# Pre-norm block-softmax attention followed by a routed mixture-of-experts feed-forward

A Trainium2 kernel in raw Bass, and a series of changes to it. Each change is traced through the code, then its result is given.

Eight batches run as a software pipeline: each engine walks its own order string, a fill, a `Fori` of two trips with two steps each, and a drain. The tensor engine makes projections, scores and expert products in PSUM; ACT splits operands and evaluates `Exp` and `Tanh`; Pool and the vector engine do statistics, splitting, normalising and gating; SP moves data. Attention takes a softmax inside each block of 32 keys, with the key values and a column of ones kept per block in `VB`, and adds the normalised block results. Buffers such as `VB`, `PT`, `th`, `gsil`, `ups` and `hid` come in pairs indexed by batch or unit parity. Most handovers are semaphore counts that `Seq.times` or `Seq.pairs` computes from the batch and the unit.

## The inputs

The reference program's inputs, by name, type and shape:

~~~text
L0_attn_hidden_states: float32 [8, 256, 256]
L0_attn_Wq: float32 [256, 256]
L0_attn_Wk: float32 [256, 256]
L0_attn_Wv: float32 [256, 256]
L0_attn_Wo: float32 [256, 256]
L0_ffn_router_gate: float32 [8, 256]
L0_ffn_expert_gate_up: float32 [8, 256, 256]
L0_ffn_expert_down: float32 [8, 128, 256]
~~~

## The kernel

This version passes the check below. Parts that the changes do not touch are left out, as marked.

~~~python
from contextlib import ExitStack
import concourse.bass as bass
from concourse import mybir
ALU = mybir.AluOpType
ACT = mybir.ActivationFunctionType
AX = mybir.AxisListType
F32 = mybir.dt.float32
F32R = mybir.dt.float32r
BF16 = mybir.dt.bfloat16
P = 128
NB = 8
S = 256
TT = S // P
H = 256
KT = H // P
NH = 16
HD = H // NH
BS = 32
NBLK = S // BS
BPT = P // BS
NE = 8
NI = 128
EPS = 1e-5
SCALE = 0.25
MASKED = -1.0e30
FLOOR = 1.0e-30
Q_PART = [0, 1, 2, 0, 1, 0]
K_PART = [0, 0, 0, 1, 1, 2]
NPART = 3
DOT_ROWS = len(Q_PART) * HD
MAX_ROWS = NBLK * NPART
STACK = DOT_ROWS + MAX_ROWS
NC_ = BPT + NBLK
SC = NC_ * BS
VW = HD + 1
PW = BPT * VW
CONSTS = 224
TRIPS = 2
SP_ORDER = (
# ... lines 40 to 44 left out
ACT_ORDER = (
# ... lines 46 to 49 left out
    "x2S1 xS4 lS1 ex2.4-5 qS4 top1 kS4 sS1 ex2.6 bS1.0 th1.0-1 bS1.1 th1.2 hs1.0 bS1.2 ex2.7 bS1.3 "
    "th1.3 mS3 hs1.1-2 th1.4 hs1.3 th1.5 hs1.4 vS4 hs1.5 th1.6 ex3.0-1 oS2 hs1.6 th1.7 hs1.7 ex3.2-3",
    "x2S5 lS5 top5 ex6.4-5 sS5 bS5.0 ex6.6 th5.0 bS5.1 mS7 bS5.2 hs5.0 ex6.7 th5.1-2 ex7.0 th5.3 oS6 "
    "hs5.1 bS5.3 ex7.1 hs5.2-3 th5.4-6 ex7.2 th5.7 x2S6 lS6 ex7.3 hs5.4 top6 hs5.5 ex7.4-5 sS6 ex7.6 "
    "hs5.6 bS6.0 th6.0 hs5.7 bS6.1 ex7.7 bS6.2 th6.1-2 bS6.3 th6.3 hs6.0 oS7 hs6.1-2 th6.4 hs6.3 "
    "th6.5-6 hs6.4-5 th6.7 x2S7 hs6.6-7 lS7 top7 sS7 bS7.0-1 th7.0-1 hs7.0 th7.2 hs7.1 th7.3 bS7.2 "
    "hs7.2 bS7.3 th7.4 hs7.3 th7.5 hs7.4-5 th7.6-7 hs7.6-7",
)
POOL_ORDER = (
    "ln0 z0 ln1 qP0 kP0 ln2 qP1 kP1 ms0 qP2 ln3 kP2 ms1 res0 qP3 top0 kP3 hp0.0-1 ms2 hl0.0-1 hp0.2-3 "
    "hl0.2-3 hp0.4 hl0.4 hp0.5-6 hl0.5 hp0.7 hl0.6-7 res1",
    "ln4 top1 qP4 kP4 hp1.0 ms3 hp1.1 hl1.0 hp1.2 hl1.1 hp1.3 hl1.2 hp1.4 hl1.3 hp1.5 hl1.4 hp1.6 hl1.5 "
    "hp1.7 hl1.6-7 res2",
    "top5 ms7 hp5.0-1 hl5.0-1 hp5.2-3 res6 hl5.2 hp5.4 hl5.3 hp5.5 hl5.4 hp5.6 top6 hl5.5-6 hp5.7 hl5.7 "
    "hp6.0-1 hl6.0 hp6.2 hl6.1-2 hp6.3-4 hl6.3 res7 hp6.5 hl6.4-5 hp6.6-7 hl6.6-7 top7 hp7.0-1 hl7.0-1 "
    "hp7.2-3 hl7.2-3 hp7.4-5 hl7.4-5 hp7.6-7 hl7.6-7",
)
DVE_ORDER = (
    "ln0 nx0 w0.0-1 xS0 ln1 qS0 kS0 nx1 xS1 w0.2-3 ln2 qS1 nx2 xS2 w0.4 kS1 am0.0-7 w0.5 ln3 w0.6 qS2 "
    "kS2 am1.0-6 w0.7 am1.7 nx3 o0.0 w0.8 o0.1-7 w0.9-10 oS0 o1.0 res0 o1.1 nm0 xS3 o1.2 x2S0 am2.0 qS3 "
    "am2.1 top0 am2.2 kS3 am2.3 o1.3 am2.4 w0.11 am2.5 gd0.0 w0.12 am2.6 gd0.1 am2.7 gd0.2 o1.4 gd0.3 "
    "o1.5-6 gd0.4 w0.13 am3.0 gd0.5 o1.7 am3.1 w0.14 gd0.6 am3.2 oS1 o2.0 gd0.7",
    "am3.3 res1 ln4 am3.4 nm1 nx4 dx0.0 x2S1 o2.1 xS4 o2.2 top1 qS4 dx0.1 o2.3 kS4 am3.5 o2.4 am3.6 "
    "gd1.0 am3.7 gd1.1 o2.5 gd1.2 o2.6 gd1.3 o2.7 gd1.4 am4.0 gd1.5 am4.1 gd1.6 am4.2 oS2 o3.0 gd1.7",
# ... lines 74 to 77 left out
PE_ORDER = (
# ... lines 79 to 92 left out
SHARED = ("oT", "dn", "wo", "xT", "q", "k", "x2T", "rt", "lt", "sT", "sb", "gu", "mT", "v")
PER = {"A": 8, "B": 8, "PV": 8, "dn": 2, "gu": 8, "sb": 4}
class Seq:
    def __init__(self, trip, base):
        self.trip, self.base = trip, base
    def times(self, n, plus=0):
        fixed = n * self.base + plus
        return fixed if self.trip is None else self.trip * (2 * n) + fixed
    def pairs(self, n, plus=0):
        fixed = n * (self.base // 2) + plus
        return fixed if self.trip is None else self.trip * n + fixed
    @property
    def parity(self):
        return self.base % 2
    def minus(self, n):
        return Seq(self.trip, self.base - n)
def wait(eng, sem, value):
    if isinstance(value, int) and value <= 0:
        return
    eng.wait_ge(sem, value)
def units(text):
    for word in text.split():
        name, _, index = word.partition(".")
        first, _, last = (index or "0").partition("-")
        for k in range(int(first), int(last or first) + 1):
            yield name[:-1], int(name[-1]), k
def walk(eng, order):
    fill, steady, drain = order
    for stage, b, k in units(fill):
        yield stage, Seq(None, b), k
    with eng.Fori(0, TRIPS) as trip:
        for step in range(2):
            for stage, b, k in units(steady):
                yield stage, Seq(trip, b + step), k
    for stage, b, k in units(drain):
        yield stage, Seq(None, b), k
# ... lines 129 to 143 left out
BANK, BEFORE = shared_banks()
def preln_block_attention_moe(nc, x, wqkv, wo, wr, wgu, wdn, consts, tables, blocks, selc, out, parts_d, max_d):
    with ExitStack() as ctx:
        def sb(name, shape, dt):
            return ctx.enter_context(nc.sbuf_tensor(name, shape, dt))
        def pb(name):
            return ctx.enter_context(nc.psum_tensor(name, [P, 512], F32))
        def sem(name):
            return ctx.enter_context(nc.semaphore(name))
        wqkv_h, wqkv_l = (sb(f"wqkv_{n}", [P, KT, 3 * H], F32R) for n in "hl")
        wo_h, wo_l = (sb(f"wo_{n}", [P, KT, H], F32R) for n in "hl")
        wgu_h, wgu_l = (sb(f"wgu_{n}", [P, NE, KT, 2, NI], F32R) for n in "hl")
        wdn_h, wdn_l = (sb(f"wdn_{n}", [P, NE, H], F32R) for n in "hl")
        wr_sb = sb("wr_sb", [P, KT, NE], F32)
        wr_parts = sb("wr_parts", [P, KT, 2, NE], F32R)
        raw = [sb(f"raw{n}", [P, 3 * H], F32) for n in range(2)]
        cst = sb("cst", [P, CONSTS], F32)
        ident_f = cst[:, 0:P]
        norm = cst[:, P + NC_:P + NC_ + TT]
        before = cst[:, 152:216].rearrange("p (a b) -> p a b", a=NE)
        add_parts = cst[0:2 * NE, 216:CONSTS]
        tables_b = sb("tables_b", [P, 3, P], BF16)
        ident_b, mask_a, mask_b = (tables_b[:, n, :] for n in range(3))
        sel = sb("sel", [MAX_ROWS, NE, P], BF16)
        minus_half = sb("minus_half", [P, TT], F32)
        x_sb = sb("x_sb", [P, TT, H], F32)
        stats = [sb(f"stats{n}", [P, TT, 6], F32) for n in range(2)]
        mv = [sb(f"mv{n}", [P, TT, 2], F32) for n in range(2)]
# ... lines 172 to 176 left out
        rest = [sb(f"rest{n}", [P, KT, S], F32) for n in range(2)]
        QS = [sb(f"QS{n}", [STACK, NH, S], BF16) for n in range(2)]
        KS = [sb(f"KS{n}", [STACK, NH, S], BF16) for n in range(2)]
        VB = [sb(f"VB{n}", [P, TT, NH, PW], F32) for n in range(2)]
        nmax = sb("nmax", [P, 16, NH], F32)
        mpart = sb("mpart", [P, NPART, 16 * NH], BF16)
        mrest = sb("mrest", [P, 16 * NH], F32)
        mt_sb = sb("mt_sb", [P, NPART, S], BF16)
        PT = [sb(f"PT{n}", [P, 2, SC], F32) for n in range(2)]
        linv = sb("linv", [P, 2, NC_], F32)
        oblk = sb("oblk", [P, 2, HD, NC_], F32)
        o_sb = sb("o_sb", [P, TT, H], F32)
        ot_h, ot_l = (sb(f"ot_{n}", [P, KT, S], F32R) for n in "hl")
        xres = sb("xres", [P, TT, H], F32)
        x1 = [sb(f"x1{n}", [P, TT, H], F32) for n in range(2)]
        xn2 = sb("xn2", [P, TT, H], F32)
        x2_h, x2_l = (sb(f"x2_{n}", [P, KT, S], F32R) for n in "hl")
        lparts = sb("lparts", [2 * NE, S], F32)
        logit = sb("logit", [P, TT, NE], F32)
        lmax = sb("lmax", [P, TT], F32)
# ... lines 197 to 215 left out
        SA = [pb(f"SA{n}") for n in range(2)]
        SB = [pb(f"SB{n}") for n in range(2)]
        PO = [pb(f"PO{n}") for n in range(2)]
        X = [pb(f"X{n}") for n in range(2)]
# ... lines 220 to 234 left out
        hi_copied = {s: sem(f"{s}_hi") for s in ("xT", "oT", "x2T", "q", "k")}
        rest_done, mid_done, low_done = sem("rest_done"), sem("mid_done"), sem("low_done")
        parts_stored = sem("parts_stored")
        stack_loaded = [sem(f"stack_loaded{n}") for n in range(2)]
        a_ready, a_max = sem("a_ready"), sem("a_max")
        m_high, m_rest, m_mid, m_low = sem("m_high"), sem("m_rest"), sem("m_mid"), sem("m_low")
        m_stored, m_loaded = sem("m_stored"), sem("m_loaded")
        b_ready, exp_done = sem("b_ready"), sem("exp_done")
        pv_ready, pv_drained = sem("pv_ready"), sem("pv_drained")
        inv_done, o_done = sem("inv_done"), sem("o_done")
        lmax_done, ldiff_done, lexp_done = sem("lmax_done"), sem("ldiff_done"), sem("lexp_done")
        cmp_done, tied_done, beats_done, rank_done = sem("cmp_done"), sem("tied_done"), sem("beats_done"), sem("rank_done")
        picked_done, psumm_done, pinv_done, score_done = sem("picked_done"), sem("psumm_done"), sem("pinv_done"), sem("score_done")
        s_high, s_rest, s_mid, s_low = sem("s_high"), sem("s_rest"), sem("s_mid"), sem("s_low")
        tanh_done, act_done, hid_done, hid_hi, hid_lo = sem("tanh_done"), sem("act_done"), sem("hid_done"), sem("hid_hi"), sem("hid_lo")
        out_stored = [sem(f"out_stored{n}") for n in range(2)]
        chunks = []
        for kt in range(KT):
            chunks.append((wqkv[:, kt, :], 3 * H, wqkv_h[:, kt, :], wqkv_l[:, kt, :]))
        N_QKV = len(chunks)
        chunks.append((wo.rearrange("p k n -> p (k n)"), KT * H,
                       wo_h[:, :, :].rearrange("p k n -> p (k n)"), wo_l[:, :, :].rearrange("p k n -> p (k n)")))
        N_WO = len(chunks)
# ... lines 258 to 260 left out
        N_GU = len(chunks)
# ... lines 262 to 264 left out
        N_DN = len(chunks)
# ... lines 266 to 268 left out
        def stand_alone(eng):
            eng.sem_inc(waits_met, 1)
        def row(t, b):
            return t[bass.ds(b.times(1), 1)].rearrange("a p t h -> (a p) t h") if b.trip is not None else t[b.base]
        def x_bank(product, b, k=0):
            return X[BANK[product, b.base, k]]
        @block.sync
        def _(sp):
            def load_chunk(n):
                if n >= 2:
                    sp.wait_ge(lo_split, n - 1)
                sp.dma_start(raw[n % 2][:, 0:chunks[n][1]], chunks[n][0]).then_inc(raw_loaded[n % 2], 16)
            sp.dma_start(x_sb[:, :, :], x_v[0]).then_inc(x_loaded, 16)
            sp.sem_inc(out_stored[1], 1)
            sp.dma_start(cst[:, :], consts).then_inc(consts_loaded, 16)
            load_chunk(0)
            load_chunk(1)
# ... lines 286 to 291 left out
            for stage, b, k in walk(sp, SP_ORDER):
                if stage == "w":
                    load_chunk(k + 2)
                if stage == "xload":
                    wait(sp, xn_done, b.times(TT))
                    stand_alone(sp)
                    sp.dma_start(x_sb[:, :, :], row(x_v, b)).then_inc(x_loaded, 16)
                if stage == "xres":
                    wait(sp, x1_done, b.times(TT))
                    stand_alone(sp)
                    sp.dma_start(xres[:, :, :], row(x_v, b)).then_inc(xres_loaded, 16)
                if stage in ("qP", "kP"):
# ... lines 304 to 306 left out
                    if n == 0 and not (b.trip is None and b.base < 2):
                        wait(sp, stack_loaded[b.parity], b.pairs(16 * 12))
                        stand_alone(sp)
                    sp.dma_start(parts_d[b.parity, n].rearrange("(t q) p s -> q t (p s)", q=P),
# ... lines 311 to 340 left out
        def _(act):
            def split_hi(n):
                act.wait_ge(raw_loaded[n % 2], 16 * (n // 2 + 1))
                nc.scalar.copy(chunks[n][2], raw[n % 2][:, 0:chunks[n][1]]).then_inc(hi_split, 1)
            for stage, b, k in walk(act, ACT_ORDER):
                if stage == "w":
                    split_hi(k)
                if stage == "w" and k == 1:
                    act.wait_ge(wr_loaded, 16)
                    nc.scalar.copy(wr_parts[:, :, 0, :], wr_sb[:, :, :]).then_inc(wr_split, 1)
                if stage in ("xS", "oS", "x2S"):
# ... lines 352 to 354 left out
                    reader, n = {"xT": ("v", 1), "oT": ("wo", 1), "x2T": ("gu", NE)}[product]
                    act.wait_ge(ready[product], b.times(1, 1))
                    wait(act, ready[reader], b.times(n))
                    nc.scalar.copy(hi[:, :, :], bank[:, :].rearrange("p (k s) -> p k s", k=KT))\
                        .then_inc(hi_copied[product], 1)
                if stage in ("qS", "kS"):
                    product, n = ("q", 0) if stage == "qS" else ("k", 1)
                    bank = x_bank(product, b)
                    act.wait_ge(ready[product], b.times(1, 1))
                    wait(act, parts_stored, b.times(16 * 2))
                    nc.scalar.copy(parts[:, n, :, 0, :], bank[:, :].rearrange("p (k s) -> p k s", k=KT))\
                        .then_inc(hi_copied[product], 1)
                if stage == "vS":
                    bank = x_bank("v", b)
                    act.wait_ge(ready["v"], b.times(1, 1))
                    if b.trip is None and b.base < 2:
                        act.wait_ge(v_cleared, (BPT + 2) * (b.base + 1))
                    else:
                        act.wait_ge(pv_ready, b.times(8, -8))
                    for j in range(BPT):
                        q = slice(BS * j, BS * (j + 1))
                        dst = VB[b.parity][q, :, :, VW * j:VW * j + HD]
                        src = bank[q, :].rearrange("p (t h d) -> p t h d", t=TT, h=NH)
                        last = nc.scalar.copy(dst, src)
                    last.then_inc(drained["v"], 1)
                if stage == "mS":
                    bank = x_bank("mT", b)[:, :].bitcast(BF16)
                    act.wait_ge(ready["mT"], b.times(1, 1))
                    wait(act, m_stored, b.times(16))
                    nc.scalar.copy(mt_sb[:, :, :], bank[:, 0:NPART * S].rearrange("p (a s) -> p a s", a=NPART))\
                        .then_inc(drained["mT"], 1)
                if stage == "ex":
                    if k >= 2 or not (b.trip is None and b.base == 0):
                        act.wait_ge(pv_ready, b.times(8, k - 1))
                    for h in (2 * k, 2 * k + 1):
                        act.wait_ge(b_ready, b.times(NH, h + 1))
                        nc.scalar.activation(PT[k % 2][:, h % 2, :], SB[h % 2][:, 0:SC], ACT.Exp, scale=SCALE)\
                            .then_inc(exp_done, 1)
                if stage == "lS":
                    bank = x_bank("rt", b)
                    act.wait_ge(ready["rt"], b.times(1, 1))
                    wait(act, ready["lt"], b.times(1))
                    nc.scalar.copy(lparts[:, :], bank[0:2 * NE, 0:S]).then_inc(drained["rt"], 1)
                if stage == "top":
                    act.wait_ge(ldiff_done, b.times(1, 1))
                    wait(act, picked_done, b.times(1))
                    nc.scalar.activation(lexp[:, :, :], ldiff[:, :, :], ACT.Exp).then_inc(lexp_done, 1)
                if stage == "sS":
                    bank = x_bank("sT", b)[:, :].bitcast(BF16)
                    act.wait_ge(ready["sT"], b.times(1, 1))
                    wait(act, ready["sb"], b.times(4))
                    nc.scalar.copy(st_sb[:, :], bank[0:MAX_ROWS, 0:S]).then_inc(drained["sT"], 1)
                if stage == "bS":
                    bank = x_bank("sb", b, k)
                    act.wait_ge(ready["sb"], b.times(4, k + 1))
                    if not (b.trip is None and b.base == 0):
                        act.wait_ge(drained["gu"], b.times(NE, 2 * k + 2 - NE))
                    nc.scalar.copy(sbc[:, 2 * k:2 * k + 2, :], bank[:, :].rearrange("p (e s) -> p e s", e=2))\
                        .then_inc(drained["sb"], 1)
                if stage == "th":
                    bank = x_bank("gu", b, k)
                    act.wait_ge(ready["gu"], b.times(NE, k + 1))
                    if k >= 2 or not (b.trip is None and b.base == 0):
                        act.wait_ge(drained["gu"], b.times(NE, k - 1))
                    nc.scalar.activation(th[k % 2][:, :], bank[:, 0:S], ACT.Tanh, scale=0.5).then_inc(tanh_done, 1)
                if stage == "hs":
                    act.wait_ge(hid_done, b.times(NE, k + 1))
                    wait(act, ready["dn"], b.times(TT))
                    nc.scalar.copy(hid_h[:, k, :], hid[k % 2][:, :]).then_inc(hid_hi, 1)
        @block.gpsimd
        def _(pool):
            nc.gpsimd.memset(minus_half[:, :], -0.5).then_inc(half_set, 1)
            nc.gpsimd.memset(nmax[:, NC_:16, :], 0.0).then_inc(half_set, 1)
            pool.wait_ge(half_set, 2)
            for stage, b, k in walk(pool, POOL_ORDER):
                if stage == "z":
                    for n in range(2):
                        if n:
                            pool.wait_ge(v_cleared, n * (BPT + 2))
                        nc.gpsimd.memset(VB[n][:, :, :, :], 0.0).then_inc(v_cleared, 1)
                        pool.wait_ge(v_cleared, n * (BPT + 2) + 1)
                        sums = VB[n][:, :, :, :].rearrange("p t h (j v) -> p (t h j) v", v=VW)
                        nc.gpsimd.memset(sums[:, :, HD], FLOOR).then_inc(v_cleared, 1)
                        for j in range(BPT):
                            pool.wait_ge(v_cleared, n * (BPT + 2) + 2 + j)
                            nc.gpsimd.memset(VB[n][BS * j:BS * (j + 1), :, :, VW * j + HD:VW * (j + 1)], 1.0)\
                                .then_inc(v_cleared, 1)
                    pool.wait_ge(v_cleared, 2 * (BPT + 2))
                if stage in ("ln", "res"):
                    n = 0 if stage == "ln" else 1
                    pool.wait_ge(mv_done[n], b.times(TT, TT))
                    wait(pool, xn2_done if n else xn_done, b.times(TT))
                    stand_alone(pool)
                    nc.gpsimd.tensor_scalar(veps[n][:, :], mv[n][:, :, 1], EPS, None, ALU.add)\
                        .then_inc(veps_done[n], 1)
                    pool.wait_ge(veps_done[n], b.times(1, 1))
                    nc.gpsimd.tensor_tensor(rstd[n][:, :], veps[n][:, :], minus_half[:, :], ALU.pow)\
                        .then_inc(rstd_done[n], 1)
                if stage in ("qP", "kP"):
                    n = 0 if stage == "qP" else 1
                    pool.wait_ge(rest_done, b.times(2, n + 1))
                    wait(pool, parts_stored, b.times(16 * 2))
                    stand_alone(pool)
                    nc.gpsimd.tensor_copy(parts[:, n, :, 1, :], rest[n][:, :, :]).then_inc(mid_done, 1)
                    pool.wait_ge(mid_done, b.times(2, n + 1))
                    nc.gpsimd.tensor_tensor(parts[:, n, :, 2, :], rest[n][:, :, :], parts[:, n, :, 1, :],
                                            ALU.subtract).then_inc(low_done, 1)
                if stage == "ms":
                    m = nmax[:, :, :].rearrange("p c h -> p (c h)")
                    pool.wait_ge(a_max, b.times(NH, NH))
                    wait(pool, ready["mT"], b.times(1))
                    stand_alone(pool)
                    nc.gpsimd.tensor_copy(mpart[:, 0, :], m).then_inc(m_high, 1)
                    pool.wait_ge(m_high, b.times(1, 1))
                    nc.gpsimd.tensor_tensor(mrest[:, :], m, mpart[:, 0, :], ALU.subtract).then_inc(m_rest, 1)
                    pool.wait_ge(m_rest, b.times(1, 1))
                    stand_alone(pool)
                    nc.gpsimd.tensor_copy(mpart[:, 1, :], mrest[:, :]).then_inc(m_mid, 1)
                    pool.wait_ge(m_mid, b.times(1, 1))
                    nc.gpsimd.tensor_tensor(mpart[:, 2, :], mrest[:, :], mpart[:, 1, :], ALU.subtract)\
                        .then_inc(m_low, 1)
                if stage == "top":
                    pool.wait_ge(score_done, b.times(1, 1))
                    wait(pool, ready["sT"], b.times(1))
                    stand_alone(pool)
                    nc.gpsimd.tensor_copy(spart[:, :, 0, :], score[:, :, :]).then_inc(s_high, 1)
                    pool.wait_ge(s_high, b.times(1, 1))
                    nc.gpsimd.tensor_tensor(srest[:, :, :], score[:, :, :], spart[:, :, 0, :], ALU.subtract)\
                        .then_inc(s_rest, 1)
                    pool.wait_ge(s_rest, b.times(1, 1))
                    stand_alone(pool)
                    nc.gpsimd.tensor_copy(spart[:, :, 1, :], srest[:, :, :]).then_inc(s_mid, 1)
                    pool.wait_ge(s_mid, b.times(1, 1))
                    nc.gpsimd.tensor_tensor(spart[:, :, 2, :], srest[:, :, :], spart[:, :, 1, :], ALU.subtract)\
                        .then_inc(s_low, 1)
                if stage == "hp":
                    pool.wait_ge(act_done, b.times(NE, k + 1))
                    pool.wait_ge(drained["gu"], b.times(NE, k + 1))
                    if k >= 2 or not (b.trip is None and b.base == 0):
                        pool.wait_ge(hid_hi, b.times(NE, k - 1))
                        pool.wait_ge(hid_lo, b.times(NE, k - 1))
                    nc.gpsimd.tensor_tensor(hid[k % 2][:, :], gsil[k % 2][:, :], ups[k % 2][:, :], ALU.mult)\
                        .then_inc(hid_done, 1)
                if stage == "hl":
                    pool.wait_ge(hid_hi, b.times(NE, k + 1))
                    pool.wait_ge(hid_done, b.times(NE, k + 1))
                    wait(pool, ready["dn"], b.times(TT))
                    nc.gpsimd.tensor_tensor(hid_l[:, k, :], hid[k % 2][:, :], hid_h[:, k, :].bitcast(F32),
                                            ALU.subtract).then_inc(hid_lo, 1)
        @block.vector
        def _(dve):
            def split_lo(n):
                dve.wait_ge(hi_split, n + 1)
                dve.wait_ge(raw_loaded[n % 2], 16 * (n // 2 + 1))
                nc.vector.tensor_tensor(chunks[n][3], raw[n % 2][:, 0:chunks[n][1]], chunks[n][2].bitcast(F32),
                                        ALU.subtract).then_inc(lo_split, 1)
            def layernorm_stats(n, b, src):
                for t in range(TT):
                    nc.vector.bn_stats(stats[n][:, t, :], src[:, t, :]).then_inc(stats_done[n], 1)
                for t in range(TT):
                    dve.wait_ge(stats_done[n], b.times(TT, t + 1))
                    stand_alone(dve)
                    nc.vector.bn_aggr(mv[n][:, t, :], stats[n][:, t, :]).then_inc(mv_done[n], 1)
            def normalise(n, b, dst, src, done):
                dve.wait_ge(rstd_done[n], b.times(1, 1))
                for t in range(TT):
                    nc.vector.tensor_scalar(dst[:, t, :], src[:, t, :], mv[n][:, t, 0:1], rstd[n][:, t:t + 1],
                                            ALU.subtract, ALU.mult).then_inc(done, 1)
            for stage, b, k in walk(dve, DVE_ORDER):
                if stage == "w" and k == 2:
# ... lines 525 to 530 left out
                if stage == "nx":
                    wait(dve, ready["xT"], b.times(1))
                    normalise(0, b, xn, x_sb, xn_done)
                if stage == "w":
                    split_lo(k)
                if stage in ("xS", "oS", "x2S"):
# ... lines 537 to 540 left out
                    dve.wait_ge(hi_copied[product], b.times(1, 1))
                    wait(dve, ready[reader], b.times(n))
                    nc.vector.tensor_tensor(lo[:, :, :], bank[:, :].rearrange("p (k s) -> p k s", k=KT),
                                            hi[:, :, :].bitcast(F32), ALU.subtract).then_inc(drained[product], 1)
                if stage in ("qS", "kS"):
                    product, n = ("q", 0) if stage == "qS" else ("k", 1)
                    bank = x_bank(product, b)
                    dve.wait_ge(hi_copied[product], b.times(1, 1))
                    wait(dve, low_done, b.times(2))
                    nc.vector.tensor_tensor(rest[n][:, :, :], bank[:, :].rearrange("p (k s) -> p k s", k=KT),
                                            parts[:, n, :, 0, :], ALU.subtract)\
                        .then_inc(rest_done, 1)
                if stage == "am":
                    if k == 0:
                        wait(dve, m_low, b.times(1))
                    for h in (2 * k, 2 * k + 1):
                        dve.wait_ge(a_ready, b.times(NH, h + 1))
                        nc.vector.tensor_reduce(nmax[:, 0:NC_, h], SA[h % 2][:, 0:SC]
                                                .rearrange("p (c s) -> p c s", s=BS), AX.X, ALU.max, negate=True)\
                            .then_inc(a_max, 1)
                if stage == "o":
                    po = PO[k % 2][:, 0:2 * NC_ * VW].rearrange("p (h c v) -> p h c v", h=2, v=VW)
                    dve.wait_ge(pv_ready, b.times(8, k + 1))
                    wait(dve, pv_drained, b.times(8, k))
                    nc.vector.reciprocal(linv[:, :, :], po[:, :, :, HD]).then_inc(inv_done, 1)
                    dve.wait_ge(inv_done, b.times(8, k + 1))
                    wait(dve, o_done, b.times(16, 2 * k))
                    for h in range(2):
                        last = nc.vector.tensor_tensor(oblk[:, h, :, :].rearrange("p d c -> p c d"), po[:, h, :, 0:HD],
                                                linv[:, h, :].unsqueeze(2).to_broadcast([P, NC_, HD]), ALU.mult)
                    last.then_inc(pv_drained, 1)
                    dve.wait_ge(pv_drained, b.times(8, k + 1))
                    if k == 0:
                        wait(dve, ready["oT"], b.times(1))
                    for t, c in ((0, slice(NBLK, NC_)), (1, slice(0, NBLK))):
                        nc.vector.tensor_reduce(
                            o_sb[:, t, 2 * HD * k:2 * HD * (k + 1)].rearrange("p (h d) -> p h d", h=2),
                            oblk[:, :, :, c], AX.X, ALU.add).then_inc(o_done, 1)
                if stage == "res":
                    bank = x_bank("wo", b)
                    y = x1[b.parity]
                    dve.wait_ge(ready["wo"], b.times(1, 1))
                    dve.wait_ge(xres_loaded, b.times(16, 16))
                    if not (b.trip is None and b.base < 2):
                        dve.wait_ge(out_stored[b.parity], b.pairs(16 * TT, b.parity))
                    for t in range(TT):
                        nc.vector.scalar_tensor_tensor(out=y[:, t, :], in0=bank[:, H * t:H * (t + 1)],
                                                       scalar=norm[:, t:t + 1], in1=xres[:, t, :],
                                                       op0=ALU.mult, op1=ALU.add).then_inc(x1_done, 1)
                    dve.wait_ge(x1_done, b.times(TT, TT))
                    layernorm_stats(1, b, y)
                if stage == "nm":
                    wait(dve, ready["x2T"], b.times(1))
                    normalise(1, b, xn2, x1[b.parity], xn2_done)
                if stage == "top":
# ... lines 596 to 599 left out
                    dve.wait_ge(drained["lt"], b.times(1, 1))
                    nc.vector.tensor_reduce(lmax[:, :], logit[:, :, :], AX.X, ALU.max).then_inc(lmax_done, 1)
                    dve.wait_ge(lmax_done, b.times(1, 1))
                    wait(dve, lexp_done, b.times(1))
                    nc.vector.tensor_tensor(ldiff[:, :, :], logit[:, :, :],
                                            lmax[:, :].unsqueeze(2).to_broadcast([P, TT, NE]), ALU.subtract)\
                        .then_inc(ldiff_done, 1)
                    for t in range(TT):
                        mine = logit[:, t, :].unsqueeze(2).to_broadcast([P, NE, NE])
                        other = logit[:, t, :].unsqueeze(1).to_broadcast([P, NE, NE])
                        nc.vector.tensor_tensor(equal[:, t], other, mine, ALU.is_equal).then_inc(cmp_done, 1)
                        nc.vector.tensor_tensor(above[:, t], other, mine, ALU.is_gt).then_inc(cmp_done, 1)
                    dve.wait_ge(cmp_done, b.times(2 * TT, 2 * TT))
                    nc.vector.tensor_tensor(equal[:, :, :, :], equal[:, :, :, :],
# ... lines 614 to 618 left out
                    dve.wait_ge(beats_done, b.times(1, 1))
                    nc.vector.tensor_reduce(rank[:, :, :], beats[:, :, :, :], AX.X, ALU.add).then_inc(rank_done, 1)
                    dve.wait_ge(rank_done, b.times(1, 1))
                    dve.wait_ge(lexp_done, b.times(1, 1))
# ... lines 623 to 625 left out
                    dve.wait_ge(picked_done, b.times(1, 1))
                    nc.vector.tensor_reduce(psumm[:, :], picked[:, :, :], AX.X, ALU.add).then_inc(psumm_done, 1)
                    dve.wait_ge(psumm_done, b.times(1, 1))
                    wait(dve, s_low, b.times(1))
                    wait(dve, s_rest, b.times(1))
                    nc.vector.reciprocal(pinv[:, :], psumm[:, :]).then_inc(pinv_done, 1)
                    dve.wait_ge(pinv_done, b.times(1, 1))
                    nc.vector.tensor_tensor(score[:, :, :], picked[:, :, :],
                                            pinv[:, :].unsqueeze(2).to_broadcast([P, TT, NE]), ALU.mult)\
                        .then_inc(score_done, 1)
                if stage == "gd":
                    bank = x_bank("gu", b, k)
                    dve.wait_ge(tanh_done, b.times(NE, k + 1))
                    dve.wait_ge(drained["sb"], b.times(4, k // 2 + 1))
                    if k >= 2 or not (b.trip is None and b.base == 0):
                        dve.wait_ge(hid_done, b.times(NE, k - 1))
                    nc.vector.scalar_tensor_tensor(out=gsil[k % 2][:, :], in0=th[k % 2][:, :], scalar=1.0,
                                                   in1=bank[:, 0:S], op0=ALU.add, op1=ALU.mult).then_inc(act_done, 1)
                    last = nc.vector.scalar_tensor_tensor(out=ups[k % 2][:, :], in0=bank[:, S:2 * S], scalar=0.5,
                                                          in1=sbc[:, k, :], op0=ALU.mult, op1=ALU.mult)
                    last.then_inc(drained["gu"], 1)
                if stage == "dx":
                    bank = x_bank("dn", b, k)
                    dve.wait_ge(ready["dn"], b.times(TT, k + 1))
                    dve.wait_ge(x1_done, b.times(TT, TT))
                    nc.vector.tensor_tensor(x1[b.parity][:, k, :], bank[:, 0:H], x1[b.parity][:, k, :], ALU.add)\
# ... lines 652 to 654 left out
            def three_products(dst, lhs, rhs, ks, first, last):
                todo = [(k, p) for k in ks for p in ((0, 0), (0, 1), (1, 0))]
                for n, (k, (a, c)) in enumerate(todo):
                    ins = pe.matmul(dst, lhs(a, k), rhs(c, k), start=first and n == 0,
                                    stop=last and n == len(todo) - 1)
                return ins
# ... lines 661 to 803 left out
                    last = three_products(bank[:, 0:H], lambda a, e: (hid_h, hid_l)[a][:, e, P * k:P * (k + 1)],
                                          lambda a, e: (wdn_h, wdn_l)[a][:, e, :], range(NE), True, True)
                    last.then_inc(ready["dn"], 1)
def constants():
    import numpy as np
    c, tab = np.zeros((P, CONSTS), np.float32), np.zeros((P, 3 * P), np.float32)
    p = np.arange(P)
    c[:, 0:P] = np.eye(P)
    blk = p // BS
    for t in range(TT):
        c[:, P + NC_ + t] = 1.0 / (BPT * t + blk + 1 + 1e-6)
    e = np.arange(NE)
    c[:, 152:216] = (e[None, :] < e[:, None]).reshape(-1)[None, :]
    q, k = p[:, None], p[None, :]
    c[0:2 * NE, 216:CONSTS] = np.arange(2 * NE)[:, None] % NE == e[None, :]
    tab[:, 0:P] = np.eye(P)
    tab[:, P:2 * P] = np.where((q // BS == k // BS) & (k > q), MASKED, 0.0)
    tab[:, 2 * P:3 * P] = np.where(q > k, MASKED, 0.0)
    r = np.arange(MAX_ROWS)
# ... lines 823 to 827 left out
def kernel(L0_attn_hidden_states, L0_attn_Wq, L0_attn_Wk, L0_attn_Wv, L0_attn_Wo, L0_ffn_router_gate,
# ... lines 829 to 832 left out
    def on_partitions(w):
        return w.T.reshape(KT, P, -1).transpose(1, 0, 2)
# ... lines 835 to 845 left out
    args = {n: nc.dram_tensor(n, a.shape, F32, kind="ExternalInput").ap() for n, a in arrays.items()}
    args["out"] = nc.dram_tensor("out", (NB, S, H), F32, kind="ExternalOutput").ap()
    args["parts_d"] = nc.dram_tensor("parts_d", (2, 2, H, NPART, S), BF16, kind="Internal").ap()
    args["max_d"] = nc.dram_tensor("max_d", (NPART, NBLK, NH, S), BF16, kind="Internal").ap()
# ... lines 850 to 853 left out
~~~

## The check

Each version is built for the chip and then run in the instruction-level simulator with its race detector on. The run must end, and the outputs must be finite and agree with the reference within bounds. A version can fail by a data race (a PSUM bank conflict among them), a semaphore race, a deadlock, NaN or inf, wrong values, a read of memory that it has not written, or a refusal by the build. The simulator fills memory that was never written with NaN and refuses most reads of bytes that still belong to an earlier tile.

## Change 1, to the kernel above

~~~diff
--- before.py
+++ after.py
@@ -159,6 +159,7 @@
         raw = [sb(f"raw{n}", [P, 3 * H], F32) for n in range(2)]
         cst = sb("cst", [P, CONSTS], F32)
         ident_f = cst[:, 0:P]
+        excluded = cst[:, P:P + NC_]
         norm = cst[:, P + NC_:P + NC_ + TT]
         before = cst[:, 152:216].rearrange("p (a b) -> p a b", a=NE)
         add_parts = cst[0:2 * NE, 216:CONSTS]
@@ -183,8 +184,9 @@
         mrest = sb("mrest", [P, 16 * NH], F32)
         mt_sb = sb("mt_sb", [P, NPART, S], BF16)
         PT = [sb(f"PT{n}", [P, 2, SC], F32) for n in range(2)]
+        lsum = sb("lsum", [P, 2, NC_], F32)
         linv = sb("linv", [P, 2, NC_], F32)
-        oblk = sb("oblk", [P, 2, HD, NC_], F32)
+        oblk = sb("oblk", [P, 2, NC_, HD], F32)
         o_sb = sb("o_sb", [P, TT, H], F32)
         ot_h, ot_l = (sb(f"ot_{n}", [P, KT, S], F32R) for n in "hl")
         xres = sb("xres", [P, TT, H], F32)
@@ -241,7 +243,7 @@
         m_stored, m_loaded = sem("m_stored"), sem("m_loaded")
         b_ready, exp_done = sem("b_ready"), sem("exp_done")
         pv_ready, pv_drained = sem("pv_ready"), sem("pv_drained")
-        inv_done, o_done = sem("inv_done"), sem("o_done")
+        sum_done, inv_done, o_done = sem("sum_done"), sem("inv_done"), sem("o_done")
         lmax_done, ldiff_done, lexp_done = sem("lmax_done"), sem("ldiff_done"), sem("lexp_done")
         cmp_done, tied_done, beats_done, rank_done = sem("cmp_done"), sem("tied_done"), sem("beats_done"), sem("rank_done")
         picked_done, psumm_done, pinv_done, score_done = sem("picked_done"), sem("psumm_done"), sem("pinv_done"), sem("score_done")
@@ -368,7 +370,7 @@
                     bank = x_bank("v", b)
                     act.wait_ge(ready["v"], b.times(1, 1))
                     if b.trip is None and b.base < 2:
-                        act.wait_ge(v_cleared, (BPT + 2) * (b.base + 1))
+                        act.wait_ge(v_cleared, (BPT + 1) * (b.base + 1))
                     else:
                         act.wait_ge(pv_ready, b.times(8, -8))
                     for j in range(BPT):
@@ -430,16 +432,13 @@
                 if stage == "z":
                     for n in range(2):
                         if n:
-                            pool.wait_ge(v_cleared, n * (BPT + 2))
+                            pool.wait_ge(v_cleared, n * (BPT + 1))
                         nc.gpsimd.memset(VB[n][:, :, :, :], 0.0).then_inc(v_cleared, 1)
-                        pool.wait_ge(v_cleared, n * (BPT + 2) + 1)
-                        sums = VB[n][:, :, :, :].rearrange("p t h (j v) -> p (t h j) v", v=VW)
-                        nc.gpsimd.memset(sums[:, :, HD], FLOOR).then_inc(v_cleared, 1)
                         for j in range(BPT):
-                            pool.wait_ge(v_cleared, n * (BPT + 2) + 2 + j)
+                            pool.wait_ge(v_cleared, n * (BPT + 1) + 1 + j)
                             nc.gpsimd.memset(VB[n][BS * j:BS * (j + 1), :, :, VW * j + HD:VW * (j + 1)], 1.0)\
                                 .then_inc(v_cleared, 1)
-                    pool.wait_ge(v_cleared, 2 * (BPT + 2))
+                    pool.wait_ge(v_cleared, 2 * (BPT + 1))
                 if stage in ("ln", "res"):
                     n = 0 if stage == "ln" else 1
                     pool.wait_ge(mv_done[n], b.times(TT, TT))
@@ -561,12 +560,17 @@
                 if stage == "o":
                     po = PO[k % 2][:, 0:2 * NC_ * VW].rearrange("p (h c v) -> p h c v", h=2, v=VW)
                     dve.wait_ge(pv_ready, b.times(8, k + 1))
+                    wait(dve, inv_done, b.times(8, k))
+                    nc.vector.tensor_tensor(lsum[:, :, :], po[:, :, :, HD],
+                                            excluded.unsqueeze(1).to_broadcast([P, 2, NC_]), ALU.add)\
+                        .then_inc(sum_done, 1)
+                    dve.wait_ge(sum_done, b.times(8, k + 1))
                     wait(dve, pv_drained, b.times(8, k))
-                    nc.vector.reciprocal(linv[:, :, :], po[:, :, :, HD]).then_inc(inv_done, 1)
+                    nc.vector.reciprocal(linv[:, :, :], lsum[:, :, :]).then_inc(inv_done, 1)
                     dve.wait_ge(inv_done, b.times(8, k + 1))
                     wait(dve, o_done, b.times(16, 2 * k))
                     for h in range(2):
-                        last = nc.vector.tensor_tensor(oblk[:, h, :, :].rearrange("p d c -> p c d"), po[:, h, :, 0:HD],
+                        last = nc.vector.tensor_tensor(oblk[:, h, :, :], po[:, h, :, 0:HD],
                                                 linv[:, h, :].unsqueeze(2).to_broadcast([P, NC_, HD]), ALU.mult)
                     last.then_inc(pv_drained, 1)
                     dve.wait_ge(pv_drained, b.times(8, k + 1))
@@ -575,7 +579,7 @@
                     for t, c in ((0, slice(NBLK, NC_)), (1, slice(0, NBLK))):
                         nc.vector.tensor_reduce(
                             o_sb[:, t, 2 * HD * k:2 * HD * (k + 1)].rearrange("p (h d) -> p h d", h=2),
-                            oblk[:, :, :, c], AX.X, ALU.add).then_inc(o_done, 1)
+                            oblk[:, :, c, :].rearrange("p h c d -> p h d c"), AX.X, ALU.add).then_inc(o_done, 1)
                 if stage == "res":
                     bank = x_bank("wo", b)
                     y = x1[b.parity]
@@ -810,6 +814,9 @@
     p = np.arange(P)
     c[:, 0:P] = np.eye(P)
     blk = p // BS
+    own = np.concatenate([np.repeat((BPT + blk)[:, None], NBLK, 1), np.repeat(blk[:, None], BPT, 1)], 1)
+    j = np.concatenate([np.arange(NBLK), np.arange(BPT)])[None, :]
+    c[:, P:P + NC_] = j > own
     for t in range(TT):
         c[:, P + NC_ + t] = 1.0 / (BPT * t + blk + 1 + 1e-6)
     e = np.arange(NE)
~~~

The change drops the FLOOR fill of VB, adds a constant excluded to the softmax sums through a new buffer lsum, and stores oblk block-major. Two things are to be checked: whether excluded is 1 exactly at the (row, block) entries of po whose sum is zero, and whether the new v_cleared and sum_done counts order every write of VB, lsum and linv against its readers.

`c[:, P:P + NC_] = j > own` fills columns 128 to 139, and `norm` starts at 140. Entries 0 to 7 compare blocks 0 to 7 with 4 + p // 32, entries 8 to 11 compare blocks 0 to 3 with p // 32, matching the slices for `t` 1 and 0. A block past `own` holds only keys later than the query; `tab[:, 2 * P:3 * P]` gives those -1e30, so `Exp` yields 0. Other blocks' keys meet 0.0 in that sum column, so the sum is 0 and `lsum` is 1. A block up to `own` contains its maximum, whose exponential is near 1, and gets 0 added.

Pool's `z` makes 1 + 4 increments per buffer, 10 in all, and ACT awaits 5 and 10. `lsum` is rewritten after `inv_done` reaches `b.times(8, k)`, the previous reciprocal, and read after `sum_done` reaches `b.times(8, k + 1)`. `linv` is rewritten after the previous multiply's `pv_drained` and read after `inv_done`. `oblk` is written as (c, d) and reduced as (d, c), so `AX.X` adds over blocks.

Verdict: it passes the check.

Result: the version passed the check.

## Change 2, to the kernel above

~~~diff
--- before.py
+++ after.py
@@ -184,7 +184,7 @@
         mt_sb = sb("mt_sb", [P, NPART, S], BF16)
         PT = [sb(f"PT{n}", [P, 2, SC], F32) for n in range(2)]
         linv = sb("linv", [P, 2, NC_], F32)
-        oblk = sb("oblk", [P, 2, HD, NC_], F32)
+        oblk = sb("oblk", [P, 2, NC_, HD], F32)
         o_sb = sb("o_sb", [P, TT, H], F32)
         ot_h, ot_l = (sb(f"ot_{n}", [P, KT, S], F32R) for n in "hl")
         xres = sb("xres", [P, TT, H], F32)
@@ -565,17 +565,17 @@
                     nc.vector.reciprocal(linv[:, :, :], po[:, :, :, HD]).then_inc(inv_done, 1)
                     dve.wait_ge(inv_done, b.times(8, k + 1))
                     wait(dve, o_done, b.times(16, 2 * k))
-                    for h in range(2):
-                        last = nc.vector.tensor_tensor(oblk[:, h, :, :].rearrange("p d c -> p c d"), po[:, h, :, 0:HD],
-                                                linv[:, h, :].unsqueeze(2).to_broadcast([P, NC_, HD]), ALU.mult)
-                    last.then_inc(pv_drained, 1)
+                    parted = PO[k % 2][:, 0:2 * NC_ * VW].rearrange("p (c v) -> p c v", v=VW)
+                    nc.vector.tensor_tensor(oblk[:, :, :, :].rearrange("p h c d -> p (h c) d"), parted[:, :, 0:HD],
+                                            linv[:, :, :].rearrange("p h c -> p (h c)").unsqueeze(2)
+                                            .to_broadcast([P, 2 * NC_, HD]), ALU.mult).then_inc(pv_drained, 1)
                     dve.wait_ge(pv_drained, b.times(8, k + 1))
                     if k == 0:
                         wait(dve, ready["oT"], b.times(1))
                     for t, c in ((0, slice(NBLK, NC_)), (1, slice(0, NBLK))):
                         nc.vector.tensor_reduce(
                             o_sb[:, t, 2 * HD * k:2 * HD * (k + 1)].rearrange("p (h d) -> p h d", h=2),
-                            oblk[:, :, :, c], AX.X, ALU.add).then_inc(o_done, 1)
+                            oblk[:, :, c, :].rearrange("p h c d -> p h d c"), AX.X, ALU.add).then_inc(o_done, 1)
                 if stage == "res":
                     bank = x_bank("wo", b)
                     y = x1[b.parity]
~~~

The change stores oblk block-major and replaces the two per-head multiplies with one over both heads, which increments pv_drained. Two things are to be checked: whether the merged (h c) views of parted, linv and oblk pair each head and block with its own reciprocal, and whether the rearranged oblk slice lets tensor_reduce add over blocks and leave (h, d) in o_sb's order.

`parted` cuts the 2 * 12 * 17 = 408 columns of `PO[k % 2]` into 24 groups of 17. Group 12h + c starts at column 17 * (12h + c), where `po` keeps head h, block c. `linv` has a head step of 12, so its merged index is also 12h + c, and the reciprocal filled it from `po` in that order. `oblk` has a head step of 12 * 16 = 192 and merges into 24 rows of 16. All three operands are [P, 24, 16], and equal indices mean the same head and block. One multiply adds one to `pv_drained`, eight per batch, which is what `b.times(8, k + 1)` counts.

`oblk[:, :, c, :]` is [P, 2, blocks, 16]. The rearrangement puts blocks innermost with a step of 16, so `AX.X` adds entries 8 to 11 for `t` 0 and 0 to 7 for `t` 1. What remains is [P, 2, 16] as (h, d), the shape of the `o_sb` slice that starts at 32k. Head 2k + h lands at column 16 * (2k + h). The next multiply waits for `o_done` at `b.times(16, 2 * k)`, two per earlier unit.

Verdict: it passes the check.

Result: the version passed the check.

## Change 3, to the kernel above

~~~diff
--- before.py
+++ after.py
@@ -368,7 +368,7 @@
                     bank = x_bank("v", b)
                     act.wait_ge(ready["v"], b.times(1, 1))
                     if b.trip is None and b.base < 2:
-                        act.wait_ge(v_cleared, (BPT + 2) * (b.base + 1))
+                        act.wait_ge(v_cleared, (BPT + 1) * (b.base + 1))
                     else:
                         act.wait_ge(pv_ready, b.times(8, -8))
                     for j in range(BPT):
~~~

The change lowers the v_cleared count that ACT awaits before its first copy into each VB buffer from BPT + 2 to BPT + 1 per buffer. Two things are to be checked: whether every memset of VB[b.parity] is still ordered before the matmuls that read it after drained["v"], and whether any memset still pending at that count touches only bytes that the copies do not write.

`z` makes six chained increments per buffer: the zero fill, the `FLOOR` fill, and ones for j 0 to 3. ACT now awaits 5 for `VB[0]` and 10 for `VB[1]`. At 5 the memset of j 3 can be pending; at 10, being 6 + 4, those of j 2 and 3 of `VB[1]` can be.

`z0` ends with `pool.wait_ge(v_cleared, 2 * (BPT + 2))`, so Pool passes it only at 12, and `POOL_ORDER` puts `qP0` and `kP0` behind it. The matmuls that read `VB` multiply it by `PT`, which `ex` writes after `b_ready`. Those scores need `QS` and `KS`, stacked from `parts`, whose second and third parts Pool writes in `qP` and `kP`. All twelve memsets therefore precede those reads.

The copies write rows 32j onward, columns 17j to 17j + 15. A pending memset writes column 17j + 16 of those rows: 50 for j 2, where the copy ends at 49, and 67 for j 3, where it ends at 66. The zero fills, counts 1 and 7, are each complete before the wait for their own buffer passes. No byte is written by both a pending memset and a copy.

Verdict: it passes the check.

Result: the version passed the check.

## Change 4, to the kernel above

~~~diff
--- before.py
+++ after.py
@@ -493,7 +493,7 @@
                     if k >= 2 or not (b.trip is None and b.base == 0):
                         pool.wait_ge(hid_hi, b.times(NE, k - 1))
                         pool.wait_ge(hid_lo, b.times(NE, k - 1))
-                    nc.gpsimd.tensor_tensor(hid[k % 2][:, :], gsil[k % 2][:, :], ups[k % 2][:, :], ALU.mult)\
+                    nc.gpsimd.tensor_tensor(hid[k % 2][:, :], th[k % 2][:, :], ups[k % 2][:, :], ALU.mult)\
                         .then_inc(hid_done, 1)
                 if stage == "hl":
                     pool.wait_ge(hid_hi, b.times(NE, k + 1))
~~~

The hp stage now multiplies th[k % 2], instead of gsil[k % 2], by ups[k % 2] to form hid. Two things are to be checked: whether ACT's next Tanh into th[k % 2], which waits on drained["gu"], is ordered after Pool's read, and whether th holds at that point the factor that hid requires.

`gd0.0` reads `th[0]` into `gsil[0]`, then writes `ups[0]` and raises `drained["gu"]` to 1. `hp0.0` waits for `act_done` and `drained["gu"]` at 1, then reads `th[0]` on Pool. `th0.2` is the next Tanh into `th[0]`, and its wait, `b.times(NE, k - 1)`, is `drained["gu"]` at 1 as well. One increment releases both Pool's read and ACT's write.

The guard covered a reader on the vector engine, in front of the increment; Pool's multiply comes after it. `hid_done`, which Pool raises after the multiply, is awaited by ACT in `hs`, and the printed steady order is "th1.0-1 bS1.1 th1.2 hs1.0": the Tanh of unit 2 goes first. ACT may overwrite `th[0]` while Pool reads it, a data race.

A second fault is the value. `th` holds the tanh of half the gate, whereas `gsil` holds (`th` + 1) times the gate, so `hid` would lack that factor. The race is met first, during the run, while values are compared after it.

Verdict: it fails with a data race.

Result: the version failed with a data race.

~~~text
RaceCondition: Single-core race (core 0)
WRITE(th0) without proper synchronization with prior op READ(th0) which is Pool instruction #58, but this WRITE is only synchronized with Pool instructions through #55.
Prior Instruction I-1547 :  PL TensorTensor wait:S[gu_drained]>=1 out=[dt.float32@hid0_set:[[256, 128], [1, 256]]] in=[dt.float32@th0_set:[[256, 128], [1, 256]], dt.float32@ups0_set:[[256, 128], [1, 256]]] op=AluOpType.mult  update:S[hid_done]++1
Current Instruction I-602 : ACT Activation wait:S[gu_drained]>=1 out=[dt.float32@th0_set:[[256, 128], [1, 256]]] in=[dt.float32@X0_set:[[512, 128], [1, 256]], 0, 0.5, 0] func=ActivationFunctionType.Tanh  update:S[tanh_done]++1
~~~

## Change 5, on top of change 1

This one passes the check and is taken as given; later changes start from it.

~~~diff
--- before.py
+++ after.py
@@ -23,7 +23,6 @@
 EPS = 1e-5
 SCALE = 0.25
 MASKED = -1.0e30
-FLOOR = 1.0e-30
 Q_PART = [0, 1, 2, 0, 1, 0]
 K_PART = [0, 0, 0, 1, 1, 2]
 NPART = 3
~~~

## Change 6, on top of change 5

~~~diff
--- before.py
+++ after.py
@@ -369,7 +369,7 @@
                     bank = x_bank("v", b)
                     act.wait_ge(ready["v"], b.times(1, 1))
                     if b.trip is None and b.base < 2:
-                        act.wait_ge(v_cleared, (BPT + 1) * (b.base + 1))
+                        act.wait_ge(v_cleared, (BPT + 2) * (b.base + 1))
                     else:
                         act.wait_ge(pv_ready, b.times(8, -8))
                     for j in range(BPT):
~~~

The change raises the v_cleared count that ACT awaits before its first copy into each VB buffer from BPT + 1 to BPT + 2 per buffer. Two things are to be checked: whether the increments that Pool's z stage makes reach the awaited value for both b.base 0 and b.base 1, and whether that value covers every memset of the VB buffer being filled.

`z` occurs once in `POOL_ORDER`, as `z0`, and its loop covers both buffers. In the version it starts from, each buffer gets one zero memset and `BPT` = 4 memsets of ones. `v_cleared` thus gains 5 per buffer and ends at 10, the value of Pool's closing wait `2 * (BPT + 1)`. ACT now awaits (4 + 2) * (`b.base` + 1): 6 for `VB[0]`, 12 for `VB[1]`.

The count 6 arrives with the zero memset of `VB[1]` and covers the five of `VB[0]`, so `vS0` proceeds. The count 12 lies two above the final 10. The steady string has `vS4`, which serves batches 4 to 7, so `vS1` is a fill stage with `b.trip` None and `b.base` 1, and it takes this wait.

ACT stops at `vS1`, and its steady stages are never issued. Its `xS4` would bring `hi_copied["xT"]` to 5; the vector engine's `xS4` needs that 5 and cannot pass. `qS4` stands behind it there, so `rest_done` cannot reach the 9 that Pool's `qP4` awaits. With no engine left to add to `v_cleared`, the machine deadlocks.

Verdict: it deadlocks.

Result: the version deadlocked.

~~~text
DeadlockException: Deadlock detected!
simulate(): machine quiescent with 9 timeline(s) still parked — deadlock:
  The program has branches, so an instruction said to be still to come may never run.
  Core 0: ACT is stuck at I-450 (TensorCopy, kernel.py:379): v_cleared (Sem140) is 10 and must be >= 12. Everything found on this core that adds to it has run; PL I-1439 (Memset, kernel.py:438) is the last in program order.
  Core 0: PL is stuck at I-1465 (EventSemaphore, just before kernel.py:456): rest_done (Sem159) is 2 and must be >= 3. DVE I-2276 (TensorTensor, kernel.py:548) would add 1, but comes 1 instruction after I-2275, where DVE is stuck; 9 more instructions would add to it.
[cut]
~~~
